# Style-conditioned state-space scan layer followed by multi-head attention

A Trainium2 kernel in raw Bass, and a series of changes to it. Each change is traced through the code, then its result is given.

The kernel works in stages that pass data through DRAM tensors and shared SBUF tensors: `front` and `projections` prepare the inputs, `scan` runs the recurrence, and `back` applies the gate, the output projection, a normalisation and attention. `scan` runs 64 blocks of `TB` = 8 time steps, with buffers doubled by the block's parity `par`: the sync engine loads `x_rows`, `b_rows`, `ac` and `dx`, gpsimd masks `b_rows` and builds `c_cols`, the tensor engine forms `bx_ps` and `y_ps`, the vector engine advances and clips `state` and adds `dx`, and the scalar engine stores `y`. Within a stage, order between engines comes from counting semaphores; `y_done`, `y_added`, `raw_ready` and `clipped` start at a bias that opening memsets give them, so that the first blocks need no special case. `back` runs 16 quads of four batch entries, and each of its steps finishes the previous quad (`before`) and opens the next (`now`). The helper `reached` leaves out a wait whose count is a plain integer of zero or less.

## The inputs

The reference program's inputs, by name, type and shape:

~~~text
x: float32 [64, 128, 512]
cond_2048: float32 [64, 1024]
L0_cond_W_in: float32 [2048, 512]
L0_cond_W_conv: float32 [1024, 1, 4]
L0_cond_b_conv: float32 [1024]
L0_cond_ln_g: float32 [1024]
L0_cond_ln_b: float32 [1024]
L0_cond_W_xproj: float32 [48, 1024]
L0_cond_W_dt: float32 [16, 16]
L0_cond_b_dt: float32 [16]
L0_cond_A_log: float32 [16]
L0_cond_D: float32 [1024]
L0_cond_W_out: float32 [512, 1024]
L1_cond_q_weight: float32 [512, 512]
L1_cond_k_weight: float32 [512, 512]
L1_cond_v_weight: float32 [512, 512]
L1_cond_w_weight: float32 [512, 512]
L1_cond_u_weight: float32 [512, 512]
~~~

## The kernel

This version passes the check below. Parts that the changes do not touch are left out, as marked.

~~~python
from contextlib import ExitStack
import concourse.bass as bass
from concourse import mybir
F32 = mybir.dt.float32
BF16 = mybir.dt.bfloat16
ALU = mybir.AluOpType
ACT = mybir.ActivationFunctionType
AX_X = mybir.AxisListType.X
P = 128
NB, S, D, DI, NS = 64, 128, 512, 1024, 16
NP = 3 * NS
NQ = NB // 4
KC, DC = D // P, DI // P
GB = P // NS
NG = NB // GB
HALF = NB // 2
GH = NG // 2
TB = 8
NTB = S // TB
PAIRS = [(0, 0), (0, 1), (0, 2), (1, 0), (1, 1), (2, 0)]
KR = GB * len(PAIRS)
NH, HD = 16, 32
LN_EPS, DC_EPS = 1e-5, 1e-8
CLIP = 10.0
class Memory:
    def __init__(self, nc, ctx, prefix):
        self.nc, self.ctx, self.prefix = nc, ctx, prefix
    def sb(self, name, shape, dtype=F32):
        return self.ctx.enter_context(self.nc.sbuf_tensor(self.prefix + name, shape, dtype))
    def ps(self, name, shape):
        return self.ctx.enter_context(self.nc.psum_tensor(self.prefix + name, shape, F32))
    def sem(self, name):
        return self.ctx.enter_context(self.nc.semaphore(self.prefix + name))
def reached(engine, semaphore, value):
    if not (isinstance(value, int) and value <= 0):
        engine.wait_ge(semaphore, value)
def over(ap, shape):
    return ap.to_broadcast(shape)
# ... lines 39 to 59 left out
        def _(sp):
            for out, src in [(wx[:], d["Wx"]), (lng[:], d["ln_g"]), (lnb[:], d["ln_b"]),
                             (k["ident"][:], d["ident"]), (k["bdt"][:], d["b_dt"]), (k["alog"][:], d["A_log"]),
                             (k["blockdt"][:], d["W_dt"]),
                             (k["head_mask"][:], d["head_mask"]), (k["pick_mask"][:], d["pick_mask"]),
                             (k["conv_w"][:], d["conv_w"]), (k["conv_b"][:], d["conv_b"]),
                             (k["temb"][:], d["temb"])]:
                sp.dma_start(out, src).then_inc(loaded, 16)
            for i, w in enumerate(weights):
                reached(sp, sq_ready, i - 1)
                sp.dma_start(weight[:, i % 2], w).then_inc(w_loaded[i % 2], 16)
        @block.scalar
        def _(act):
            act.wait_ge(loaded, 16 * n_loads)
            nc.scalar.activation(style_sq[:], style[:], ACT.Square).then_inc(style_ready, 1)
            for i in range(5):
                act.wait_ge(w_loaded[i % 2], 16 * (i // 2 + 1))
                reached(act, sums_ready, i)
                nc.scalar.activation(squared[:], weight[:, i % 2], ACT.Square).then_inc(sq_ready, 1)
            act.wait_ge(biased, 5)
            nc.scalar.activation(dc[:], dc[:], ACT.Sqrt).then_inc(dc_rooted, 1)
        @block.tensor
        def _(pe):
            pe.wait_ge(style_ready, 1)
            for i in range(5):
                pe.wait_ge(sq_ready, i + 1)
                reached(pe, biased, i - 1)
                half = KC * (i >= 3)
                for o in range(KC):
                    for c in range(KC):
                        mm = pe.matmul(sums[i % 2][:, o], squared[:, c, o * P:(o + 1) * P], style_sq[:, half + c],
                                       start=c == 0, stop=c == KC - 1)
                mm.then_inc(sums_ready, 1)
            pe.wait_ge(dve, 3)
            for i, w in enumerate((k["wxg"], wxb)):
                for c in range(DC):
                    mm = pe.matmul(fold[:, i], ones[:], w[:, c], start=c == 0, stop=c == DC - 1)
            mm.then_inc(fold_ready, 1)
        @block.vector
        def _(dv):
            nc.vector.memset(ones[:], 1.0).then_inc(dve, 1)
            dv.wait_ge(loaded, 16 * n_loads)
            nc.vector.tensor_tensor(k["wxg"][:], wx[:], over(lng[:].unsqueeze(2), [P, DC, NP]), ALU.mult).then_inc(dve, 1)
            nc.vector.tensor_tensor(wxb[:], wx[:], over(lnb[:].unsqueeze(2), [P, DC, NP]), ALU.mult).then_inc(dve, 1)
            for i in range(5):
                dv.wait_ge(sums_ready, i + 1)
                nc.vector.tensor_scalar(dc[:, i], sums[i % 2][:], DC_EPS, None, ALU.add).then_inc(biased, 1)
            dv.wait_ge(fold_ready, 1)
            nc.vector.tensor_copy(k["fold"][:], fold[:]).then_inc(dve, 1)
            dv.wait_ge(dc_rooted, 1)
            nc.vector.reciprocal(dc[:], dc[:]).then_inc(dve, 1)
            dv.wait_ge(dve, 5)
            nc.vector.scalar_tensor_tensor(out=k["scales"][:, 0], in0=dc[:, 0], scalar=float(HD) ** -0.5,
                                           in1=dc[:, 1], op0=ALU.mult, op1=ALU.mult).then_inc(dve, 1)
            nc.vector.tensor_tensor(k["scales"][:, 1], dc[:, 2], style[:, KC:2 * KC], ALU.mult).then_inc(dve, 1)
            nc.vector.tensor_copy(k["scales"][:, 2:4], dc[:, 3:5]).then_inc(dve, 1)
            for i, value in enumerate((-0.5, 0.5, -1.0)):
                nc.vector.memset(k["powers"][:, i:i + 1], value).then_inc(dve, 1)
def front(nc, d, k):
    with ExitStack() as ctx:
# ... lines 120 to 148 left out
        block = ctx.enter_context(nc.Block())
        def quads(engine, step):
            step(0, 0, True, False, False)
            step(1, 1, True, True, False)
            with engine.Fori(0, NQ // 2 - 2) as j:
                step(2 * j + 2, 0, True, True, True)
                step(2 * j + 3, 1, True, True, True)
            step(NQ - 2, 0, True, True, True)
            step(NQ - 1, 1, True, True, True)
            step(NQ, 0, False, True, True)
# ... lines 159 to 173 left out
            def step(q, par, main, nat, late):
                if main:
                    reached(sp, xr_ready, DC * q)
                    if not (isinstance(q, int) and q == NQ - 1):
                        sp.dma_start(xT[:, 1 - par], d["xT"][bass.ds(q + 1, 1)].rearrange("o p c n -> (o p) c n")).then_inc(x_loaded[1 - par], 16)
                for b in range(4):
                    if nat and (late or b > 0):
                        store(4 * q + b - 5, (b + 1) % 2, b)
# ... lines 182 to 187 left out
        def _(pe):
            pe.wait_ge(consts, 64)
            def inner(q, par, c):
                n = DC * q + c
                if c == 0:
                    pe.wait_ge(x_loaded[par], 8 * q + 16 if par == 0 else 8 * q + 8)
                reached(pe, xp_ready, n - 3)
                for i in range(KC):
# ... lines 196 to 212 left out
            def step(q, par, main, nat, late):
                for b in range(4):
                    if main:
                        inner(q, par, 2 * b)
                        inner(q, par, 2 * b + 1)
                    if nat:
                        natural(q - 1, 1 - par, b)
            quads(pe, step)
        @block.vector
        def _(dv):
# ... lines 223 to 232 left out
            def taps(n, c):
                dv.wait_ge(tap_ready, n + 1)
                for i in range(1, 4):
                    if i > 1:
                        dv.wait_ge(conv_step, 2 * n + i - 1)
                    op = nc.vector.scalar_tensor_tensor(out=conv[:, c % 2], in0=padded[:, c % 2, :, i:i + S], scalar=k["conv_w"][:, c, i:i + 1],
                                                        in1=conv[:, c % 2], op0=ALU.mult, op1=ALU.add)
                    op.then_inc(conv_step if i < 3 else conv_ready, 1)
            def moment(n, b):
                u = b % 2
# ... lines 243 to 256 left out
            def step(q, par, main, nat, late):
                for b in range(4):
                    for c in (2 * b, 2 * b + 1):
                        if main:
                            add_temb(q, par, c)
                        if (main or c == 0) and not (isinstance(q, int) and q == 0 and c == 0):
                            taps(DC * q + c - 1, (c - 1) % DC)
                    if nat:
                        moment(4 * q + b - 4, b)
                        if late or b > 0:
                            split(4 * q + b - 5, (b + 1) % 2)
                        if b == 0 and late:
                            dv.wait_ge(proj_ready, 4 * q - 4)
                            nc.vector.tensor_copy(k["proj"][:, bass.ds(4 * q - 8, 4)], proj_ps[:, :, 0:NP]).then_inc(proj_taken, 1)
                            dv.wait_ge(sq_done, 4 * q - 4)
                            nc.vector.tensor_copy(k["stats"][:, bass.ds(4 * q - 8, 4)], stats[:, par]).then_inc(taken, 1)
# ... lines 273 to 300 left out
            def step(q, par, main, nat, late):
                for b in range(4):
                    for c in (2 * b, 2 * b + 1):
                        if main:
                            tap0(q, c)
                        if (main or c == 0) and not (isinstance(q, int) and q == 0 and c == 0):
                            n = DC * q + c - 1
                            act.wait_ge(conv_ready, n + 1)
                            sc = (c - 1) % DC
                            spar = par if c > 0 else 1 - par
                            if sc == 0:
                                reached(act, proj_ready, 4 * q - 4)
                            nc.scalar.activation(xc[:, spar, sc], conv[:, sc % 2].rearrange("p b t -> p (b t)"), ACT.Silu).then_inc(silu_ready, 1)
                    if nat:
                        if b == 0:
                            reached(act, taken, q - 2)
                        normalise(4 * q + b - 4, 1 - par, b)
                        if late or b > 0:
                            split(4 * q + b - 5, (b + 1) % 2, 1 - par if b > 0 else par, (b - 1) % 4)
            quads(act, step)
            split(NB - 1, 1, 1, 3)
        @block.gpsimd
        def _(pool):
            pool.wait_ge(consts, 64)
            def gains(n, u):
                pool.wait_ge(xhat_ready, n + 1)
                nc.gpsimd.tensor_tensor(xn[:, u], xn[:, u], rows[:, 0], ALU.mult).then_inc(xn_step, 1)
                pool.wait_ge(xn_step, n + 1)
                nc.gpsimd.tensor_tensor(xn[:, u], xn[:, u], rows[:, 1], ALU.add).then_inc(xn_ready, 1)
                pool.wait_ge(xn_ready, n + 1)
                reached(pool, dx_out[u], 8 * n - 8 * u)
                nc.gpsimd.tensor_tensor(dx[:, u], xn[:, u], rows[:, 2], ALU.mult).then_inc(dx_ready, 1)
            def step(q, par, main, nat, late):
                for b in range(4):
                    if nat:
                        n = 4 * q + b - 4
                        pool.wait_ge(mom_ready, n + 1)
                        if b == 0:
                            reached(pool, taken, q - 2)
                        nc.gpsimd.tensor_tensor(stats[:, 1 - par, b, 0:1], var[:, b % 2], k["powers"][:, 0:1], ALU.pow).then_inc(rs_step, 1)
                        pool.wait_ge(rs_step, 2 * n + 1)
                        nc.gpsimd.tensor_tensor(stats[:, 1 - par, b, 1:2], moments[:, b % 2, 0:1], stats[:, 1 - par, b, 0:1], ALU.mult).then_inc(rs_step, 1)
                        pool.wait_ge(rs_step, 2 * n + 2)
                        nc.gpsimd.tensor_tensor(stats[:, 1 - par, b, 1:2], stats[:, 1 - par, b, 1:2], k["powers"][:, 2:3], ALU.mult).then_inc(rs_ready, 1)
                        gains(n, b % 2)
            quads(pool, step)
def projections(nc, d, k):
    with ExitStack() as ctx:
# ... lines 349 to 369 left out
        def _(dv):
# ... lines 371 to 387 left out
            for i in range(3):
                rest = flat if i == 0 else b_rest[:, i - 1].rearrange("p b s -> p (b s)")
                op = nc.vector.tensor_copy(b_parts[:, i], rest)
                if i == 2:
                    op.then_inc(split, 1)
                else:
                    chained(op)
                    chained(nc.vector.tensor_tensor(b_rest[:, i].rearrange("p b s -> p (b s)"), rest, b_parts[:, i], ALU.subtract))
# ... lines 396 to 398 left out
            for g in range(NG):
                nc.vector.tensor_copy(chunks[:, g // GH, :, 1, g % GH], cT_ps[:, g].rearrange("p (n t) -> p n t", t=TB))
            dv.wait_ge(tanh_a, 1)
            chained(nc.vector.tensor_scalar(minus_a[:], k["alog"][:], -0.01, None, ALU.mult))
            dv.wait_ge(tanh_ready, 2)
            for g in range(NG):
                op = nc.vector.tensor_scalar(chunks[:, g // GH, :, 0, g % GH], dtT[:, g * S:(g + 1) * S].rearrange("p (n t) -> p n t", t=TB),
                                             minus_a[:], 1.0, ALU.mult, ALU.add)
            chained(op)
            nc.vector.memset(chunks[:, :, 0, 0, :, 0:1], 0.0).then_inc(chunks_ready, 1)
        @block.gpsimd
        def _(pool):
            pool.wait_ge(capped, 1)
            nc.gpsimd.tensor_tensor(half[:], norm[:], over(k["powers"][:, 1:2], [P, NB]), ALU.pow).then_inc(rooted, 1)
        @block.tensor
        def _(pe):
            for i, (src, ps, turned) in enumerate(((dt_all, dtT_ps, turned_dt), (c_all, cT_ps, turned_c))):
                pe.wait_ge(natural, i + 1)
                for g in range(NG):
                    mm = pe.transpose(ps[:, g], src[:, g * P:(g + 1) * P], k["ident"][:])
                mm.then_inc(turned, 1)
            pe.wait_ge(dtT_ready, 1)
            for i in range(2):
                pe.matmul(dt_ps[:, i * 512:(i + 1) * 512], k["blockdt"][:], dtT[:, i * 512:(i + 1) * 512],
                          start=True, stop=True).then_inc(dt_ready, 1)
        @block.scalar
        def _(act):
            nc.scalar.activation(k["alog"][:], k["alog"][:], ACT.Tanh).then_inc(tanh_a, 1)
            act.wait_ge(dt_ready, 2)
            for i in range(2):
                nc.scalar.activation(dtT[:, i * 512:(i + 1) * 512], dt_ps[:, i * 512:(i + 1) * 512], ACT.Tanh,
                                     bias=k["bdt"][:]).then_inc(tanh_ready, 1)
        @block.sync
        def _(sp):
            sp.wait_ge(split, 1)
            for i in range(3):
                sp.dma_start(d["bparts"][i].rearrange("g t c -> t g c"), b_parts[:, i].rearrange("t (g c) -> t g c", c=P)).then_inc(b_out, 16)
            sp.wait_ge(chunks_ready, 1)
            for h in range(2):
                sp.dma_start(d["chunks"][h].rearrange("n p c -> p n c"), chunks[:, h].rearrange("p n a g t -> p n (a g t)")).then_inc(chunk_out, 16)
            sp.wait_ge(b_out, 48)
            sp.wait_ge(chunk_out, 32)
def scan(nc, d, k):
    with ExitStack() as ctx:
        m = Memory(nc, ctx, "sc_")
        x_rows = m.sb("x_rows", [KR, 2, GH, TB * 512], BF16)
        b_rows = m.sb("b_rows", [KR, 2, GH, TB, P], BF16)
        mask = m.sb("mask", [KR, P], BF16)
        ac = m.sb("ac", [P, 2, 2, GH, TB])
        c_cols = m.sb("c_cols", [P, 2, GH, TB, 32])
        state = m.sb("state", [P, 2, GH, 512])
        raw = m.sb("raw", [P, GH, 512])
        dx = m.sb("dx", [P, 2, 2, 512])
        y = m.sb("y", [P, 2, 512])
        bx_ps = [m.ps(f"bx_ps{g}", [P, 512]) for g in range(GH)]
        y_ps = [m.ps(f"y_ps{i}", [P, 512]) for i in range(2)]
        sem = m.sem
        x_loaded, b_loaded, ac_loaded, dx_loaded = ([sem(f"{n}{i}") for i in range(2)] for n in ("x_loaded", "b_loaded", "ac_loaded", "dx_loaded"))
        b_masked, c_ready, bx_ready, raw_ready, clipped, y_done, y_added = (sem("b_masked"), sem("c_ready"), sem("bx_ready"),
            sem("raw_ready"), sem("clipped"), sem("y_done"), sem("y_added"))
        y_out = [sem("y_out0"), sem("y_out1")]
        mask_ready = sem("mask_ready")
        Y_BIAS, ADD_BIAS = TB, 2
        block = ctx.enter_context(nc.Block())
        def blocks(engine, step):
            for hb in range(2):
                with engine.Fori(0, 2) as dh:
                    with engine.Fori(0, NTB // 2) as j:
                        for par in range(2):
                            step(hb, dh, j, par, hb * 2 * NTB + dh * NTB + 2 * j + par)
        @block.sync
        def _(sp):
            def step(hb, dh, j, par, n):
                sp.wait_ge(y_done, TB * n)
                b0 = hb * HALF
                for i, (px, pb) in enumerate(PAIRS):
                    rows = slice(GB * i, GB * (i + 1))
                    src = d["xparts"][px, bass.ds(dh, 1), b0:b0 + HALF, bass.ds(2 * TB * j + TB * par, TB)]
                    sp.dma_start(x_rows[rows, par], src.rearrange("o (g b) t c -> (o b) g (t c)", b=GB)).then_inc(x_loaded[par], 16)
                    src = d["bparts"][pb:pb + 1, hb * GH:(hb + 1) * GH, bass.ds(2 * TB * j + TB * par, TB)]
                    sp.dma_start(b_rows[rows, par].rearrange("b g t c -> b g (t c)"),
                                 over(src.rearrange("o g t c -> o g (t c)"), [GB, GH, TB * P])).then_inc(b_loaded[par], 16)
                sp.dma_start(ac[:, par].rearrange("p a g t -> p (a g t)"),
                             d["chunks"][hb, bass.ds(2 * j + par, 1)].rearrange("o p c -> (o p) c")).then_inc(ac_loaded[par], 16)
                sp.wait_ge(y_added, 2 * n)
                for u in range(2):
                    src = d["dx"][b0:b0 + HALF, bass.ds(2 * TB * j + TB * par + 4 * u, 4), bass.ds(512 * dh, 512)]
                    sp.dma_start(dx[:, par, u], src).then_inc(dx_loaded[par], 16)
            blocks(sp, step)
        @block.gpsimd
        def _(pool):
            pool.wait_ge(mask_ready, 1)
            def step(hb, dh, j, par, n):
                jj = hb * NTB + dh * (NTB // 2) + j
                pool.wait_ge(b_loaded[par], 96 * jj + 96)
                for g in range(GH):
                    op = nc.gpsimd.tensor_tensor(b_rows[:, par, g], b_rows[:, par, g], over(mask[:].unsqueeze(1), [KR, TB, P]), ALU.mult)
                op.then_inc(b_masked, 1)
                pool.wait_ge(ac_loaded[par], 16 * jj + 16)
                pool.wait_ge(y_done, TB * n)
                for g in range(GH):
                    for u in range(2):
                        op = nc.gpsimd.tensor_tensor(c_cols[:, par, g, 4 * u:4 * u + 4], k["head_mask"][:],
                                                     over(ac[:, par, 1, g, 4 * u:4 * u + 4].unsqueeze(2), [P, 4, 32]), ALU.mult)
                op.then_inc(c_ready, 1)
            blocks(pool, step)
        @block.tensor
        def _(pe):
            def step(hb, dh, j, par, n):
                jj = hb * NTB + dh * (NTB // 2) + j
                pe.wait_ge(x_loaded[par], 96 * jj + 96)
                pe.wait_ge(b_masked, n + 1)
                def drive(t):
                    for g in range(GH):
                        pe.wait_ge(raw_ready, GH * TB * n + GH * t + g + 1)
                        pe.matmul(bx_ps[g][:], b_rows[:, par, g, t], x_rows[:, par, g, t * 512:(t + 1) * 512],
                                  start=True, stop=True).then_inc(bx_ready, 1)
                def read(t):
                    if t % 4 == 0:
                        pe.wait_ge(y_added, 2 * n + t // 4 + 1)
                    pe.wait_ge(clipped, GH * TB * n + GH * (t + 1) + GH)
                    for g in range(GH):
                        mm = pe.matmul(y_ps[t // 4][32 * g:32 * g + 32, :], c_cols[:, par, g, t], state[:, t % 2, g],
                                       start=t % 4 == 0, stop=t % 4 == 3)
                    mm.then_inc(y_done, 1)
                drive(0)
                pe.wait_ge(c_ready, n + 1)
                for t in range(TB):
                    if t < TB - 1:
                        drive(t + 1)
                    read(t)
            blocks(pe, step)
        @block.vector
        def _(dv):
            nc.vector.memset(state[:, 0], 0.0).then_inc(y_done, Y_BIAS)
            nc.vector.memset(y[:], 0.0).then_inc(y_added, ADD_BIAS)
            nc.vector.memset(raw[:], 0.0).then_inc(raw_ready, GH)
            nc.vector.tensor_copy(mask[:], k["pick_mask"][:]).then_inc(mask_ready, 1)
            nc.vector.memset(state[:, 1], 0.0).then_inc(clipped, GH)
            def step(hb, dh, j, par, n):
                jj = hb * NTB + dh * (NTB // 2) + j
                dv.wait_ge(ac_loaded[par], 16 * jj + 16)
                def advance(t, g):
                    at = GH * TB * n + GH * t + g
                    dv.wait_ge(bx_ready, at + 1)
                    dv.wait_ge(clipped, at + 1)
                    nc.vector.scalar_tensor_tensor(out=raw[:, g], in0=state[:, (t + 1) % 2, g], scalar=ac[:, par, 0, g, t:t + 1],
                                                   in1=bx_ps[g][:], op0=ALU.mult, op1=ALU.add).then_inc(raw_ready, 1)
                def clip(t, g):
                    at = GH * TB * n + GH * t + g
                    dv.wait_ge(raw_ready, at + 1 + GH)
                    if g == 0:
                        dv.wait_ge(y_done, TB * n + t + Y_BIAS - 1)
                    nc.vector.tensor_scalar(state[:, t % 2, g], raw[:, g], CLIP, -CLIP, ALU.min, ALU.max).then_inc(clipped, 1)
                def add(u):
                    dv.wait_ge(y_done, TB * n + 4 * u + 4 + Y_BIAS)
                    dv.wait_ge(dx_loaded[par], 32 * jj + 32)
                    reached(dv, y_out[u], 16 * n)
                    nc.vector.tensor_tensor(y[:, u], y_ps[u][:], dx[:, par, u], ALU.add).then_inc(y_added, 1)
                for t in range(TB):
                    advance(t, 0)
                    for g in range(1, GH):
                        advance(t, g)
                        clip(t, g - 1)
                    clip(t, GH - 1)
                    if t == 4:
                        add(0)
                add(1)
            blocks(dv, step)
        @block.scalar
        def _(act):
            def step(hb, dh, j, par, n):
                b0 = hb * HALF
                for u in range(2):
                    act.wait_ge(y_added, 2 * n + u + 1 + ADD_BIAS)
                    dst = d["y"][b0:b0 + HALF, bass.ds(2 * TB * j + TB * par + 4 * u, 4), bass.ds(512 * dh, 512)]
                    act.dma_start(dst, y[:, u]).then_inc(y_out[u], 16)
            blocks(act, step)
            for u in range(2):
                act.wait_ge(y_out[u], 16 * 4 * NTB)
def back(nc, d, k):
    with ExitStack() as ctx:
        m = Memory(nc, ctx, "ba_")
        wgate, wout = m.sb("wgate", [P, KC, DI]), m.sb("wout", [P, DC, D])
        wq, wk, wv, ww, wu = (m.sb(n, [P, KC, D]) for n in ("wq", "wk", "wv", "ww", "wu"))
        xT = m.sb("xT", [P, KC, 4 * S])
        y = m.sb("y", [P, 4, DI])
        gate = m.sb("gate", [P, 2, 4 * S])
        z = m.sb("z", [P, DC, 4 * S])
        probs = z[:, 0:4]
        probsT = z[:, 4:8]
        x_in, style, xs = m.sb("x_in", [P, 2, D]), m.sb("style", [P, 2, D]), m.sb("xs", [P, 2, D])
        x2 = m.sb("x2", [P, 4, D])
        nT = m.sb("nT", [P, KC, 4 * S])
        qT, kT, vT, oT = (m.sb(n, [P, KC, 4 * S]) for n in ("qT", "kT", "vT", "oT"))
# ... lines 594 to 599 left out
        scale_wu = m.sb("scale_wu", [P, 2, KC, 4])
        bn, moments, var, norm = m.sb("bn", [P, 2, 6]), m.sb("moments", [P, 2, 2]), m.sb("var", [P, 2, 1]), m.sb("norm", [P, 2, 2])
        largest, pause = m.sb("largest", [P, 4, 4]), m.sb("pause", [P, 1])
        main = [m.ps(f"main{i}", [P, 512]) for i in range(2)]
        side = [m.ps(f"side{i}", [P, 4, S]) for i in range(2)]
        scores = m.ps("scores", [P, 4, 4, S])
        names = """consts x_loaded y_loaded gate_ready silu_done yT_ready z_done wo_ready x2_done xs_ready bn_step mom_ready
            rs_step rs_ready n_ready nT_ready nT_copied v_ready v_copied vT_ready vT_done q_ready q_done k_ready k_copied s_ready
            max_done sub_done exp_done pT_ready pT_copied o_ready rec_done o_done w_ready u_ready fw_done fu_done f_done fT_ready
            out_done scaled ones_ready""".split()
        s = {n: m.sem(n) for n in names}
        xin_loaded, style_loaded, stored = ([m.sem(f"{n}{i}") for i in range(2)] for n in ("xin_loaded", "style_loaded", "stored"))
        block = ctx.enter_context(nc.Block())
        def quads(engine, step):
            step(0, True, False)
            with engine.Fori(1, NQ) as q:
                step(q, True, True)
            step(NQ, False, True)
        def quad_slice(q):
            return bass.ds(4 * q, 4)
        @block.sync
        def _(sp):
            for w, name in ((wout, "Wout"), (wq, "Wq"), (wk, "Wk"), (wv, "Wv"), (ww, "Ww"), (wu, "Wu")):
                sp.dma_start(w[:], d[name]).then_inc(s["consts"], 16)
            sp.dma_start(wgate[:], d["Win"][:, :, DI:2 * DI]).then_inc(s["consts"], 16)
            def step(q, now, before):
                if now:
                    reached(sp, s["gate_ready"], DC * q)
                    sp.dma_start(xT[:], d["xT"][bass.ds(q, 1)].rearrange("o p c n -> (o p) c n")).then_inc(s["x_loaded"], 16)
                    reached(sp, s["yT_ready"], DC * q)
                    sp.dma_start(y[:], d["y"][quad_slice(q)].rearrange("b t c -> t b c")).then_inc(s["y_loaded"], 16)
                    for b in range(4):
                        reached(sp, s["x2_done"], 4 * q + b - 1)
                        sp.dma_start(x_in[:, b % 2], d["x"][bass.ds(4 * q + b, 1)].rearrange("o t c -> (o t) c")).then_inc(xin_loaded[b % 2], 16)
                        reached(sp, s["xs_ready"], 4 * q + b - 1)
                        sp.dma_start(style[:, b % 2], over(d["style_rows"][bass.ds(4 * q + b, 1), 0:D], [P, D])).then_inc(style_loaded[b % 2], 16)
            quads(sp, step)
        @block.gpsimd
        def _(pool):
            def step(q, now, before):
                if now:
                    for b in range(4):
                        n, u = 4 * q + b, b % 2
                        pool.wait_ge(s["mom_ready"], n + 1)
                        reached(pool, s["n_ready"], n - 1)
                        nc.gpsimd.tensor_tensor(norm[:, u, 0:1], var[:, u], k["powers"][:, 0:1], ALU.pow).then_inc(s["rs_step"], 1)
                        pool.wait_ge(s["rs_step"], 2 * n + 1)
                        nc.gpsimd.tensor_tensor(norm[:, u, 1:2], moments[:, u, 0:1], norm[:, u, 0:1], ALU.mult).then_inc(s["rs_step"], 1)
                        pool.wait_ge(s["rs_step"], 2 * n + 2)
                        nc.gpsimd.tensor_tensor(norm[:, u, 1:2], norm[:, u, 1:2], k["powers"][:, 2:3], ALU.mult).then_inc(s["rs_ready"], 1)
                if before:
                    for b in range(4):
                        pool.wait_ge(s["out_done"], 4 * q - 3 + b)
                        pool.dma_start(d["out"][bass.ds(4 * q - 4 + b, 1)].rearrange("o t c -> (o t) c"), result[:, b % 2]).then_inc(stored[b % 2], 16)
            def ordered(q, now, before):
                step(q, False, before)
                step(q, now, False)
            quads(pool, ordered)
            for u in range(2):
                pool.wait_ge(stored[u], 16 * NB // 2)
        @block.tensor
        def _(pe):
# ... lines 662 to 674 left out
            def last_products(q):
                reached(pe, s["o_done"], 4 * q)
                for c in range(KC):
                    reached(pe, s["fw_done"], 4 * q - 4 + c)
# ... lines 679 to 682 left out
                for b in range(4):
                    reached(pe, s["out_done"], 4 * q - 4 + b - 1 if b >= 2 else 0)
                    for c in range(KC):
                        mm = pe.transpose(main[b % 2][:, c * P:(c + 1) * P], nT[:, c, b * S:(b + 1) * S], k["ident"][:])
                    mm.then_inc(s["fT_ready"], 1)
            def turn_norm(q, b):
                pe.wait_ge(s["n_ready"], 4 * q + b + 1)
                reached(pe, s["nT_copied"], 4 * q + b - 1 if b >= 2 else 0)
                for c in range(KC):
                    mm = pe.transpose(side[b % 2][:, c], xs[:, b % 2, c * P:(c + 1) * P], k["ident"][:])
                mm.then_inc(s["nT_ready"], 1)
            def v_rows(q, b):
                pe.wait_ge(s["nT_copied"], 4 * q + b + 1)
                if b < 2:
                    pe.wait_ge(s["x2_done"], 4 * q + b + 3)
                else:
                    pe.wait_ge(s["v_copied"], 4 * q + b - 1)
                products(main[b % 2][:], lambda i: nT[:, i, b * S:(b + 1) * S], lambda i: wv[:, i], "v_ready")
# ... lines 701 to 705 left out
            def q_chunk(q, c):
                reached(pe, s["v_copied"], 4 * q + 4)
                reached(pe, s["q_done"], 4 * q + c - 1 if c >= 2 else 0)
                products(main[c % 2][:], lambda i: wq[:, i, c * P:(c + 1) * P], lambda i: nT[:, i], "q_ready")
            def k_chunk(q, c):
                pe.wait_ge(s["q_done"], 4 * q + min(c, 1) + 3)
                reached(pe, s["k_copied"], 4 * q + c - 1 if c >= 2 else 0)
                products(main[c % 2][:], lambda i: wk[:, i, c * P:(c + 1) * P], lambda i: nT[:, i], "k_ready")
            def score(q, b):
# ... lines 715 to 731 left out
            def mix(q, b):
# ... lines 733 to 735 left out
                else:
                    pe.wait_ge(s["o_done"], 4 * q + b)
                for i in range(4):
                    for out, lhs in ((side[0], None), (side[1], ones)):
                        for j in range(4):
                            h = 4 * i + j
                            mm = pe.matmul(out[32 * j:32 * j + 32, i], ones[:] if lhs is not None else v[:, b, h * HD:(h + 1) * HD],
                                           probsT[:, i, j * S:(j + 1) * S], start=True, stop=True)
                mm.then_inc(s["o_ready"], 1)
            def step(q, now, before):
                if now:
                    pe.wait_ge(s["x_loaded"], 16 * q + 16)
                    pe.wait_ge(s["y_loaded"], 16 * q + 16)
                    reached(pe, s["pT_copied"], 16 * q)
                    reached(pe, s["o_done"], 4 * q)
                    for c in range(DC):
                        gate_chunk(q, c)
# ... lines 753 to 756 left out
                if now:
                    pe.wait_ge(s["z_done"], DC * q + DC)
                    for b in range(4):
                        reached(pe, s["x2_done"], 4 * q + b - 1 if b >= 2 else 0)
                        products(main[b % 2][:], lambda i: z[:, i, b * S:(b + 1) * S], lambda i: wout[:, i], "wo_ready", DC)
                    turn_norm(q, 0)
# ... lines 763 to 786 left out
        def _(act):
            def step(q, now, before):
# ... lines 789 to 798 left out
                def copy_norm(b):
                    act.wait_ge(s["nT_ready"], 4 * q + b + 1)
                    if b == 0:
                        reached(act, s["fT_ready"], 4 * q)
                    nc.scalar.activation(nT[:, :, b * S:(b + 1) * S], side[b % 2][:], ACT.Copy).then_inc(s["nT_copied"], 1)
                def copy_v(b):
                    act.wait_ge(s["v_ready"], 4 * q + b + 1)
                    nc.scalar.activation(v[:, b], main[b % 2][:], ACT.Copy).then_inc(s["v_copied"], 1)
# ... lines 807 to 822 left out
                    act.wait_ge(s["sub_done"], 4 * q + b + 1)
                    nc.scalar.activation(probs, probs, ACT.Exp).then_inc(s["exp_done"], 1)
                    for i in range(4):
                        act.wait_ge(s["pT_ready"], 16 * q + 4 * b + i + 1)
                        if i == 0:
                            reached(act, s["o_ready"], 4 * q + b)
                        nc.scalar.activation(probsT[:, i], main[i % 2][:], ACT.Copy).then_inc(s["pT_copied"], 1)
            quads(act, step)
        @block.vector
        def _(dv):
            nc.vector.memset(ones[:], 1.0).then_inc(s["ones_ready"], 1)
            def step(q, now, before):
                if before:
                    nc.vector.tensor_copy(scale_wu[:], k["scales"][:, 2:4, :, bass.ds(4 * q - 4, 4)]).then_inc(s["scaled"], 1)
                if now:
                    reached(dv, s["o_done"], 4 * q)
                    nc.vector.tensor_copy(scale[:, 0:2], k["scales"][:, 0:2, :, quad_slice(q)]).then_inc(s["scaled"], 1)
                    for c in range(DC):
                        dv.wait_ge(s["silu_done"], DC * q + c + 1)
                        dv.wait_ge(s["yT_ready"], DC * q + c + 1)
                        if c == 0:
                            reached(dv, s["o_ready"], 4 * q)
                        nc.vector.tensor_tensor(z[:, c], side[c % 2][:].rearrange("p b t -> p (b t)"), gate[:, c % 2], ALU.mult).then_inc(s["z_done"], 1)
                if before:
                    dv.wait_ge(s["scaled"], 2 * q)
                    for c in range(KC):
                        n = 4 * q - 4 + c
                        r = nT[:, c].rearrange("p (b t) -> p b t", b=4)
                        dv.wait_ge(s["w_ready"], n + 1)
                        nc.vector.tensor_tensor(r, main[0][:].rearrange("p (b t) -> p b t", b=4),
                                                over(scale_wu[:, 0, c].unsqueeze(2), [P, 4, S]), ALU.mult).then_inc(s["fw_done"], 1)
# ... lines 854 to 858 left out
                        nc.vector.tensor_tensor(nT[:, c], nT[:, c], fu[:], ALU.add).then_inc(s["f_done"], 1)
                    for b in range(4):
                        n = 4 * q - 4 + b
                        dv.wait_ge(s["fT_ready"], n + 1)
                        reached(dv, stored[b % 2], 32 * (q - 1) + 16 * (b // 2))
                        nc.vector.tensor_tensor(result[:, b % 2], main[b % 2][:], x2[:, b], ALU.add).then_inc(s["out_done"], 1)
                if not now:
                    return
                for b in range(4):
                    n, u = 4 * q + b, b % 2
                    dv.wait_ge(s["wo_ready"], n + 1)
                    dv.wait_ge(xin_loaded[u], 32 * q + 16 * (b // 2) + 16)
                    nc.vector.tensor_tensor(x2[:, b], main[u][:], x_in[:, u], ALU.add).then_inc(s["x2_done"], 1)
                    dv.wait_ge(s["x2_done"], n + 1)
                    dv.wait_ge(style_loaded[u], 32 * q + 16 * (b // 2) + 16)
                    reached(dv, s["nT_ready"], n - 1)
                    nc.vector.tensor_tensor(xs[:, u], x2[:, b], style[:, u], ALU.mult).then_inc(s["xs_ready"], 1)
                    dv.wait_ge(s["xs_ready"], n + 1)
                    nc.vector.bn_stats(bn[:, u], xs[:, u]).then_inc(s["bn_step"], 1)
                    reached(dv, s["rs_ready"], n - 1)
                    dv.wait_ge(s["bn_step"], 2 * n + 1)
                    nc.vector.memset(pause[:], 0.0)
                    nc.vector.bn_aggr(moments[:, u], bn[:, u]).then_inc(s["bn_step"], 1)
                    dv.wait_ge(s["bn_step"], 2 * n + 2)
                    nc.vector.tensor_scalar(var[:, u], moments[:, u, 1:2], LN_EPS, None, ALU.add).then_inc(s["mom_ready"], 1)
                def scale_v(b):
                    dv.wait_ge(s["vT_ready"], 4 * q + b + 1)
                    nc.vector.tensor_tensor(vT[:, :, b * S:(b + 1) * S], scores[:, b], over(scale[:, 1, :, b:b + 1], [P, KC, S]),
                                            ALU.mult).then_inc(s["vT_done"], 1)
                def scale_q(c):
                    dv.wait_ge(s["q_ready"], 4 * q + c + 1)
# ... lines 890 to 899 left out
                def most(b):
                    dv.wait_ge(s["s_ready"], 4 * q + b + 1)
                    nc.vector.tensor_reduce(largest[:], scores[:], AX_X, ALU.max).then_inc(s["max_done"], 1)
                def subtract(b):
                    dv.wait_ge(s["max_done"], 4 * q + b + 1)
                    if b == 0:
                        dv.wait_ge(s["wo_ready"], 4 * q + 4)
                    else:
                        dv.wait_ge(s["pT_ready"], 16 * q + 4 * b)
                    nc.vector.tensor_tensor(probs.rearrange("p j (i t) -> p (j i) t", i=4), scores[:].rearrange("p j i t -> p (j i) t"),
                                            over(largest[:].rearrange("p j i -> p (j i)").unsqueeze(2), [P, 16, S]), ALU.subtract).then_inc(s["sub_done"], 1)
                def output(b):
# ... lines 912 to 915 left out
                    for i in range(KC):
                        op = nc.vector.scalar_tensor_tensor(out=oT[:, i, b * S:(b + 1) * S], in0=side[0][:, i], scalar=scale[:, 1, i, b:b + 1],
                                                            in1=recip[:, i], op0=ALU.mult, op1=ALU.mult)
                    op.then_inc(s["o_done"], 1)
                most(0)
                subtract(0)
# ... lines 922 to 927 left out
def program(nc, d):
    with ExitStack() as ctx:
        m = Memory(nc, ctx, "")
        k = {"ident": m.sb("ident", [P, P]), "powers": m.sb("powers", [P, 3]), "scales": m.sb("scales", [P, 4, KC, NB])}
        with ExitStack() as ctx2:
            m = Memory(nc, ctx2, "")
            k["head_mask"] = m.sb("head_mask", [P, 4, 32])
            k["pick_mask"] = m.sb("pick_mask", [KR, P])
            with ExitStack() as ctx3:
                m = Memory(nc, ctx3, "")
                for name, shape in (("temb", [P, DC, NB]), ("conv_w", [P, DC, 4]), ("conv_b", [P, DC]), ("bdt", [P, 1]), ("alog", [P, 1]),
# ... lines 939 to 946 left out
def kernel(x, cond_2048, L0_cond_W_in, L0_cond_W_conv, L0_cond_b_conv, L0_cond_ln_g, L0_cond_ln_b, L0_cond_W_xproj, L0_cond_W_dt,
           L0_cond_b_dt, L0_cond_A_log, L0_cond_D, L0_cond_W_out, L1_cond_q_weight, L1_cond_k_weight, L1_cond_v_weight,
           L1_cond_w_weight, L1_cond_u_weight):
    import concourse.bacc as bacc
    import numpy as np
    from concourse.bass_utils import run_bass_kernel_spmd
    def chunked(a):
        a = np.asarray(a)
        return a.reshape(a.shape[0] // P, P, -1).transpose(1, 0, 2)
# ... lines 956 to 964 left out
    arrays = {
        "x": x,
        "xT": x.reshape(NQ, 4, S, KC, P).transpose(0, 4, 3, 1, 2).reshape(NQ, P, KC, 4 * S),
        "temb": chunked(np.asarray(cond_2048).T),
        "style_rows": cond_2048,
# ... lines 970 to 979 left out
        "b_dt": np.tile(np.asarray(L0_cond_b_dt), GB).reshape(P, 1),
        "A_log": np.tile(np.asarray(L0_cond_A_log), GB).reshape(P, 1),
# ... lines 982 to 993 left out
    for name, a in arrays.items():
        a = np.ascontiguousarray(a)
        fed[f"in_{name}"] = a
        d[name] = nc.dram_tensor(f"in_{name}", a.shape, mybir.dt.from_np(a.dtype), kind="ExternalInput").ap()
    d["xparts"] = nc.dram_tensor("xparts", (3, 2, NB, S, 512), BF16, kind="Internal").ap()
    d["bparts"] = nc.dram_tensor("bparts", (3, NG, S, P), BF16, kind="Internal").ap()
    d["chunks"] = nc.dram_tensor("chunks", (2, NTB, P, 2 * GH * TB), F32, kind="Internal").ap()
    d["dx"] = nc.dram_tensor("dx", (NB, S, DI), F32, kind="Internal").ap()
    d["y"] = nc.dram_tensor("y", (NB, S, DI), F32, kind="Internal").ap()
    d["out"] = nc.dram_tensor("out", (NB, S, D), F32, kind="ExternalOutput").ap()
# ... lines 1004 to 1007 left out
~~~

## The check

Each version is built for the chip and then run in the instruction-level simulator with its race detector on. The run must end, and the outputs must be finite and agree with the reference within bounds. A version can fail by a data race (a PSUM bank conflict among them), a semaphore race, a deadlock, NaN or inf, wrong values, a read of memory that it has not written, or a refusal by the build. The simulator fills memory that was never written with NaN and refuses most reads of bytes that still belong to an earlier tile.

## Change 1, to the kernel above

~~~diff
--- before.py
+++ after.py
@@ -458,7 +458,7 @@
             sem("raw_ready"), sem("clipped"), sem("y_done"), sem("y_added"))
         y_out = [sem("y_out0"), sem("y_out1")]
         mask_ready = sem("mask_ready")
-        Y_BIAS, ADD_BIAS = TB, 2
+        Y_BIAS, ADD_BIAS, OUT_BIAS = TB + 1, 3, 16
         block = ctx.enter_context(nc.Block())
         def blocks(engine, step):
             for hb in range(2):
@@ -469,7 +469,7 @@
         @block.sync
         def _(sp):
             def step(hb, dh, j, par, n):
-                sp.wait_ge(y_done, TB * n)
+                sp.wait_ge(y_done, TB * n + 1)
                 b0 = hb * HALF
                 for i, (px, pb) in enumerate(PAIRS):
                     rows = slice(GB * i, GB * (i + 1))
@@ -480,7 +480,7 @@
                                  over(src.rearrange("o g t c -> o g (t c)"), [GB, GH, TB * P])).then_inc(b_loaded[par], 16)
                 sp.dma_start(ac[:, par].rearrange("p a g t -> p (a g t)"),
                              d["chunks"][hb, bass.ds(2 * j + par, 1)].rearrange("o p c -> (o p) c")).then_inc(ac_loaded[par], 16)
-                sp.wait_ge(y_added, 2 * n)
+                sp.wait_ge(y_added, 2 * n + 1)
                 for u in range(2):
                     src = d["dx"][b0:b0 + HALF, bass.ds(2 * TB * j + TB * par + 4 * u, 4), bass.ds(512 * dh, 512)]
                     sp.dma_start(dx[:, par, u], src).then_inc(dx_loaded[par], 16)
@@ -495,7 +495,7 @@
                     op = nc.gpsimd.tensor_tensor(b_rows[:, par, g], b_rows[:, par, g], over(mask[:].unsqueeze(1), [KR, TB, P]), ALU.mult)
                 op.then_inc(b_masked, 1)
                 pool.wait_ge(ac_loaded[par], 16 * jj + 16)
-                pool.wait_ge(y_done, TB * n)
+                pool.wait_ge(y_done, TB * n + 1)
                 for g in range(GH):
                     for u in range(2):
                         op = nc.gpsimd.tensor_tensor(c_cols[:, par, g, 4 * u:4 * u + 4], k["head_mask"][:],
@@ -515,7 +515,7 @@
                                   start=True, stop=True).then_inc(bx_ready, 1)
                 def read(t):
                     if t % 4 == 0:
-                        pe.wait_ge(y_added, 2 * n + t // 4 + 1)
+                        pe.wait_ge(y_added, 2 * n + t // 4 + 2)
                     pe.wait_ge(clipped, GH * TB * n + GH * (t + 1) + GH)
                     for g in range(GH):
                         mm = pe.matmul(y_ps[t // 4][32 * g:32 * g + 32, :], c_cols[:, par, g, t], state[:, t % 2, g],
@@ -532,6 +532,8 @@
         def _(dv):
             nc.vector.memset(state[:, 0], 0.0).then_inc(y_done, Y_BIAS)
             nc.vector.memset(y[:], 0.0).then_inc(y_added, ADD_BIAS)
+            for u in range(2):
+                nc.vector.memset(raw[:, u], 0.0).then_inc(y_out[u], OUT_BIAS)
             nc.vector.memset(raw[:], 0.0).then_inc(raw_ready, GH)
             nc.vector.tensor_copy(mask[:], k["pick_mask"][:]).then_inc(mask_ready, 1)
             nc.vector.memset(state[:, 1], 0.0).then_inc(clipped, GH)
@@ -553,7 +555,7 @@
                 def add(u):
                     dv.wait_ge(y_done, TB * n + 4 * u + 4 + Y_BIAS)
                     dv.wait_ge(dx_loaded[par], 32 * jj + 32)
-                    reached(dv, y_out[u], 16 * n)
+                    dv.wait_ge(y_out[u], 16 * n + OUT_BIAS)
                     nc.vector.tensor_tensor(y[:, u], y_ps[u][:], dx[:, par, u], ALU.add).then_inc(y_added, 1)
                 for t in range(TB):
                     advance(t, 0)
@@ -575,7 +577,7 @@
                     act.dma_start(dst, y[:, u]).then_inc(y_out[u], 16)
             blocks(act, step)
             for u in range(2):
-                act.wait_ge(y_out[u], 16 * 4 * NTB)
+                act.wait_ge(y_out[u], 16 * 4 * NTB + OUT_BIAS)
 def back(nc, d, k):
     with ExitStack() as ctx:
         m = Memory(nc, ctx, "ba_")
@@ -612,7 +614,8 @@
         block = ctx.enter_context(nc.Block())
         def quads(engine, step):
             step(0, True, False)
-            with engine.Fori(1, NQ) as q:
+            step(1, True, True)
+            with engine.Fori(2, NQ) as q:
                 step(q, True, True)
             step(NQ, False, True)
         def quad_slice(q):
~~~

The change raises `Y_BIAS` and `ADD_BIAS` by one with the waits on `y_done` and `y_added`, starts `y_out` at 16 through two memsets of `raw[:, u]` before the full memset of `raw`, and peels `step(1, True, True)` in `back`. Two things are to be checked: whether the overlapping memsets of `raw` are ordered, and whether every `y_out` wait counts the same stores as before.

`nc.vector.memset(raw[:, u], 0.0).then_inc(y_out[u], OUT_BIAS)` runs for `u` = 0 and 1 and writes groups 0 and 1 of the `GH` = 4 groups of `raw`. The next line, `nc.vector.memset(raw[:], 0.0).then_inc(raw_ready, GH)`, writes all four groups, so groups 0 and 1 are written twice. The first two memsets signal only `y_out`, and the vector engine first waits on `y_out` in `add`, long after. No `wait_ge` stands between the three memsets, so the full memset rewrites `raw[:, 0]` with nothing that orders it behind the first write.

This is a write-after-write race under the check's detector. All of these memsets store 0.0, so a chip would be left with the same bytes in any order; only the check's rule is broken.

Each `y_out[u]` now starts at 16, and each store adds 16. `dv.wait_ge(y_out[u], 16 * n + OUT_BIAS)` therefore still means n stores, and the closing wait for 16 * 64 + 16 = 1040 still means all 64. Those counts hold, so the overlapping memsets alone decide.

Verdict: it fails with a data race.

Result: the version failed with a data race.

~~~text
RaceCondition: Single-core race (core 0)
WRITE(sc_raw) without proper synchronization with prior op WRITE(sc_raw) which is DVE instruction #1045, but this WRITE is only synchronized with DVE instructions through #1042.
Prior Instruction I-5084 : DVE Memset out=[dt.float32@sc_raw_set:[[2048, 128], [1, 512]]] mode=Const constant=0  update:S[sc_y_out0]+=16
Current Instruction I-5086 : DVE Memset out=[dt.float32@sc_raw_set:[[2048, 128], [1, 2048]]] mode=Const constant=0  update:S[sc_raw_ready]+=4
~~~

## Change 2, to the kernel above

~~~diff
--- before.py
+++ after.py
@@ -515,7 +515,7 @@
                                   start=True, stop=True).then_inc(bx_ready, 1)
                 def read(t):
                     if t % 4 == 0:
-                        pe.wait_ge(y_added, 2 * n + t // 4 + 1)
+                        pe.wait_ge(y_added, 2 * n + t // 4 + 2)
                     pe.wait_ge(clipped, GH * TB * n + GH * (t + 1) + GH)
                     for g in range(GH):
                         mm = pe.matmul(y_ps[t // 4][32 * g:32 * g + 32, :], c_cols[:, par, g, t], state[:, t % 2, g],
~~~

The change raises by one the `y_added` count that the tensor engine's `read(t)` waits for at `t % 4 == 0` in `scan`. Two things are to be checked: whether the `add` that brings `y_added` to the new count can run without the `read(t)` that waits for it, and whether each `y_ps[t // 4]` is restarted only after its previous sum has been added.

`y_added` starts at `ADD_BIAS` = 2 and gains one per `add`. At `t` = 0 the new count `2 * n + 2` means 2n adds, the last being `add(1)` of block n-1. It waits for the eight reads of block n-1, which the tensor engine issues before block n. At `t` = 4 the count `2 * n + 3` means 2n + 1 adds, the last being `add(0)` of block n. It needs reads 0 to 3 of block n, that block's `dx`, and the n earlier stores of `y[:, 0]`. It follows `clip(4, 3)` on the vector engine; the clips of `t` = 4 need reads only through `t` = 2, and `drive(4)` is issued before `read(3)`. Neither add needs the read that waits for it, so no circle forms.

`start=t % 4 == 0` restarts `y_ps[0]` at `t` = 0 and `y_ps[1]` at `t` = 4. Their sums from block n-1 are consumed by adds number 2n - 1 and 2n. The waits demand 2n and 2n + 1 adds, one more than each restart requires, so both sums have been read.

Verdict: it passes the check.

Result: the version passed the check.

## Change 3, on top of change 2

~~~diff
--- before.py
+++ after.py
@@ -458,7 +458,7 @@
             sem("raw_ready"), sem("clipped"), sem("y_done"), sem("y_added"))
         y_out = [sem("y_out0"), sem("y_out1")]
         mask_ready = sem("mask_ready")
-        Y_BIAS, ADD_BIAS = TB, 2
+        Y_BIAS, ADD_BIAS, OUT_BIAS = TB + 1, 3, 16
         block = ctx.enter_context(nc.Block())
         def blocks(engine, step):
             for hb in range(2):
@@ -469,7 +469,7 @@
         @block.sync
         def _(sp):
             def step(hb, dh, j, par, n):
-                sp.wait_ge(y_done, TB * n)
+                sp.wait_ge(y_done, TB * n + 1)
                 b0 = hb * HALF
                 for i, (px, pb) in enumerate(PAIRS):
                     rows = slice(GB * i, GB * (i + 1))
@@ -495,7 +495,7 @@
                     op = nc.gpsimd.tensor_tensor(b_rows[:, par, g], b_rows[:, par, g], over(mask[:].unsqueeze(1), [KR, TB, P]), ALU.mult)
                 op.then_inc(b_masked, 1)
                 pool.wait_ge(ac_loaded[par], 16 * jj + 16)
-                pool.wait_ge(y_done, TB * n)
+                pool.wait_ge(y_done, TB * n + 1)
                 for g in range(GH):
                     for u in range(2):
                         op = nc.gpsimd.tensor_tensor(c_cols[:, par, g, 4 * u:4 * u + 4], k["head_mask"][:],
@@ -532,7 +532,9 @@
         def _(dv):
             nc.vector.memset(state[:, 0], 0.0).then_inc(y_done, Y_BIAS)
             nc.vector.memset(y[:], 0.0).then_inc(y_added, ADD_BIAS)
-            nc.vector.memset(raw[:], 0.0).then_inc(raw_ready, GH)
+            for u in range(2):
+                nc.vector.memset(raw[:, u], 0.0).then_inc(y_out[u], OUT_BIAS)
+            nc.vector.memset(raw[:, 2:GH], 0.0).then_inc(raw_ready, GH)
             nc.vector.tensor_copy(mask[:], k["pick_mask"][:]).then_inc(mask_ready, 1)
             nc.vector.memset(state[:, 1], 0.0).then_inc(clipped, GH)
             def step(hb, dh, j, par, n):
@@ -553,7 +555,7 @@
                 def add(u):
                     dv.wait_ge(y_done, TB * n + 4 * u + 4 + Y_BIAS)
                     dv.wait_ge(dx_loaded[par], 32 * jj + 32)
-                    reached(dv, y_out[u], 16 * n)
+                    dv.wait_ge(y_out[u], 16 * n + OUT_BIAS)
                     nc.vector.tensor_tensor(y[:, u], y_ps[u][:], dx[:, par, u], ALU.add).then_inc(y_added, 1)
                 for t in range(TB):
                     advance(t, 0)
@@ -575,7 +577,7 @@
                     act.dma_start(dst, y[:, u]).then_inc(y_out[u], 16)
             blocks(act, step)
             for u in range(2):
-                act.wait_ge(y_out[u], 16 * 4 * NTB)
+                act.wait_ge(y_out[u], 16 * 4 * NTB + OUT_BIAS)
 def back(nc, d, k):
     with ExitStack() as ctx:
         m = Memory(nc, ctx, "ba_")
@@ -612,7 +614,8 @@
         block = ctx.enter_context(nc.Block())
         def quads(engine, step):
             step(0, True, False)
-            with engine.Fori(1, NQ) as q:
+            step(1, True, True)
+            with engine.Fori(2, NQ) as q:
                 step(q, True, True)
             step(NQ, False, True)
         def quad_slice(q):
~~~

The change raises `Y_BIAS` and `ADD_BIAS` by one with several waits, starts `y_out` at `OUT_BIAS` through memsets of `raw[:, u]`, clears the rest of `raw` separately, and peels one step in `back`. Two things are to be checked: whether `raw` is cleared without unordered writes, and whether the sync engine's `y_added` wait keeps `dx[:, par]` intact until both earlier `add` calls have read it.

The memsets of `raw[:, u]` for `u` = 0 and 1 and of `raw[:, 2:GH]` name groups 0, 1 and 2 to 3, so each group is written once. `advance(0, 0)` of block 0 waits for `clipped`, whose first increments come from the memset of `state[:, 1]`, queued behind all three. VectorE's queue is strict FIFO by the Trainium skill's PSUM page, so that increment covers the clears, and `raw` is in order.

`y_added` now starts at 3, while the sync engine still has `sp.wait_ge(y_added, 2 * n)`. That is 2n - 3 adds, whereas blocks 0 to n-2 make 2n - 2. At n = 2, which refills `dx[:, 0]`, the count 4 is the bias 3 plus `add(0)` of block 0. The earlier wait on `y_done` asks for 17, the bias 9 plus the eight reads of block 0, and `add(1)` of block 0 itself waits for 17 before it starts.

Both are released by the same read. The load of `dx[:, 0, 1]` can thus write while `add(1)` reads those bytes: a data race, which on a chip could mix block 2's values into block 0's output.

Verdict: it fails with a data race.

Result: the version failed with a data race.

~~~text
RaceCondition: Single-core race (core 0)
WRITE(sc_dx) without proper synchronization with prior op READ(sc_dx) which is DVE instruction #1115, but this WRITE is only synchronized with DVE instructions through #1114. The current op is SDMA packets on HWDGE queue of SP (qSPDynamicHW) engines 0,1,2,3,4,5,6,7,8,9,10,11,12,13,14,15 (#534 on engine 0).
Prior Instruction I-5383 : DVE TensorTensor wait:S[sc_y_out1]>=R[DVE_tmp_5283] out=[dt.float32@sc_y_set+512:[[1024, 128], [1, 512]]] in=[dt.float32@sc_y_ps1_set:[[512, 128], [1, 512]], dt.float32@sc_dx_set+512:[[2048, 128], [1, 512]]] op=AluOpType.add  update:S[sc_y_added]++1
[cut]
~~~

## Change 4, to the kernel above

~~~diff
--- before.py
+++ after.py
@@ -469,7 +469,7 @@
         @block.sync
         def _(sp):
             def step(hb, dh, j, par, n):
-                sp.wait_ge(y_done, TB * n)
+                sp.wait_ge(y_done, TB * n + 1)
                 b0 = hb * HALF
                 for i, (px, pb) in enumerate(PAIRS):
                     rows = slice(GB * i, GB * (i + 1))
~~~

The change raises by one the `y_done` count that the sync engine waits for before it loads a block in `scan`. Two things are to be checked: whether the matmuls that bring `y_done` to `TB * n + 1` depend on no load issued after that wait, and whether `x_rows`, `b_rows` and `ac` of parity `par` have been fully read when they are refilled.

`y_done` starts at `Y_BIAS` = 8 and gains one per `read(t)`. The count `TB * n + 1` therefore means 8(n - 1) + 1 reads, the last being `read(0)` of block n-1. That read needs `x_loaded`, `b_masked`, `c_ready` and the `ac` values of block n-1, all fed by loads that the sync engine issued in its step n-1. The adds queued ahead on the vector engine belong to block n-2 and use that block's `dx`. For n = 0 the count 1 is below the bias. No load behind the wait is needed.

The buffers of parity `par` last held block n-2, and 8(n - 1) reads include its `read(7)`. `drive(7)` is issued before `read(7)`, and the TensorE page of the Trainium skill has matmuls complete in program order, so `x_rows` and `b_rows` have been read. `read(7)` also waits for all 32 clips of its block, and each `clip` waits for its `advance`, the reader of `ac`. gpsimd's reads of `ac` precede `c_ready`, which the tensor engine awaited. Every refill follows its readers.

Verdict: it passes the check.

Result: the version passed the check.

## Change 5, to the kernel above

~~~diff
--- before.py
+++ after.py
@@ -480,7 +480,7 @@
                                  over(src.rearrange("o g t c -> o g (t c)"), [GB, GH, TB * P])).then_inc(b_loaded[par], 16)
                 sp.dma_start(ac[:, par].rearrange("p a g t -> p (a g t)"),
                              d["chunks"][hb, bass.ds(2 * j + par, 1)].rearrange("o p c -> (o p) c")).then_inc(ac_loaded[par], 16)
-                sp.wait_ge(y_added, 2 * n)
+                sp.wait_ge(y_added, 2 * n + 1)
                 for u in range(2):
                     src = d["dx"][b0:b0 + HALF, bass.ds(2 * TB * j + TB * par + 4 * u, 4), bass.ds(512 * dh, 512)]
                     sp.dma_start(dx[:, par, u], src).then_inc(dx_loaded[par], 16)
~~~

The change raises by one the `y_added` count that the sync engine waits for before it loads `dx[:, par]` in `scan`. Two things are to be checked: whether the `add` that brings `y_added` to `2 * n + 1` needs no load queued behind that wait, and whether both halves of `dx[:, par]` have been read when they are refilled.

`y_added` starts at `ADD_BIAS` = 2 and gains one per `add`, two per block. The count `2 * n + 1` means 2n - 1 adds, the last being `add(0)` of block n-1. It waits for four reads of block n-1, for that block's `dx_loaded`, and for the stores of `y[:, 0]` from blocks before it. The sync engine issued every load of block n-1, `dx` included, in its step n-1, ahead of this wait. The loads of `x_rows`, `b_rows` and `ac` for block n also stand ahead of it. For n = 0 the count 1 is below the bias of 2. Nothing that `add(0)` of block n-1 uses is queued behind the wait.

`dx[:, par]` was last filled for block n-2. Its halves are read by `add(0)` and `add(1)` of that block, which are adds number 2n - 3 and 2n - 2. The increment `.then_inc(y_added, 1)` sits on the add itself, so it marks the end of the read. A wait for 2n - 1 adds covers both numbers, and both halves are free when the two loads are issued.

Verdict: it passes the check.

Result: the version passed the check.

## Change 6, to the kernel above

~~~diff
--- before.py
+++ after.py
@@ -495,7 +495,7 @@
                     op = nc.gpsimd.tensor_tensor(b_rows[:, par, g], b_rows[:, par, g], over(mask[:].unsqueeze(1), [KR, TB, P]), ALU.mult)
                 op.then_inc(b_masked, 1)
                 pool.wait_ge(ac_loaded[par], 16 * jj + 16)
-                pool.wait_ge(y_done, TB * n)
+                pool.wait_ge(y_done, TB * n + 1)
                 for g in range(GH):
                     for u in range(2):
                         op = nc.gpsimd.tensor_tensor(c_cols[:, par, g, 4 * u:4 * u + 4], k["head_mask"][:],
~~~

The change raises by one the `y_done` count that the gpsimd engine waits for before it writes `c_cols[:, par]` in `scan`. Two things are to be checked: whether `read` can bring `y_done` to `TB * n + 1` without the `c_ready` increment behind that wait, and whether `c_cols[:, par]` is rewritten only after the earlier block's matmuls have read it.

`y_done` starts at `Y_BIAS` = 8, so `TB * n + 1` means 8(n - 1) + 1 reads, up to `read(0)` of block n-1. In that block's tensor step, `pe.wait_ge(c_ready, n + 1)` with the block's own number asks for n increments of `c_ready`, and the n-th comes at the end of gpsimd's step n-1. The `b_masked` count it needs is likewise n, given in gpsimd's step n-1. gpsimd reaches the changed wait only in step n, after both. At n = 0 the count 1 is below the bias. `read(0)` of block n-1 therefore never depends on the `c_ready` increment behind the wait.

`c_cols[:, par]` last served block n-2, whose eight reads take `c_cols[:, par, g, t]` as their stationary operand. Each `read(t)` puts `mm.then_inc(y_done, 1)` on the last of its four matmuls, and matmuls complete in program order by the Trainium skill's TensorE page. Blocks 0 to n-2 give 8(n - 1) increments above the bias. The wait asks for one more, so every one of those matmuls has read its columns before the rewrite.

Verdict: it passes the check.

Result: the version passed the check.

## Change 7, to the kernel above

~~~diff
--- before.py
+++ after.py
@@ -835,7 +835,6 @@
                 if before:
                     nc.vector.tensor_copy(scale_wu[:], k["scales"][:, 2:4, :, bass.ds(4 * q - 4, 4)]).then_inc(s["scaled"], 1)
                 if now:
-                    reached(dv, s["o_done"], 4 * q)
                     nc.vector.tensor_copy(scale[:, 0:2], k["scales"][:, 0:2, :, quad_slice(q)]).then_inc(s["scaled"], 1)
                     for c in range(DC):
                         dv.wait_ge(s["silu_done"], DC * q + c + 1)
~~~

The change removes the vector engine's wait on `o_done` before it copies the next quad's values into `scale[:, 0:2]` in `back`. Two things are to be checked: whether every earlier read of `scale`, those in `output(b)` included, is ordered before that copy, and whether the later writes to `z`, which shares its bytes with `probs` and `probsT`, are ordered by the waits that remain.

`output(b)` issues, for each `i`, a `scalar_tensor_tensor` with `scalar=scale[:, 1, i, b:b + 1]`, and only the last of the four carries `op.then_inc(s["o_done"], 1)`. Four batch entries make four increments per quad, so a count of `4 * q` stands for every such read of all earlier quads. The next vector step opens with the copy into `scale_wu` and then the copy into `scale[:, 0:2]`. With the `o_done` line gone, no wait stands from `def step` down to that second copy. It rewrites `scale[:, 1]` with nothing that orders it after the reads in `output(3)` of the previous quad, which is a write-after-read race.

The vector queue is strict FIFO by the Trainium skill's PSUM page, and the `scale_wu` copy lies between, so a chip would very likely have loaded those scalars already. What is broken is the check's rule.

The writes to `z[:, c]` keep `reached(dv, s["o_ready"], 4 * q)` at `c == 0`. `o_ready` is incremented by the last matmul of `mix`, which reads `probsT`, so `z` still waits for that reader. The fault lies at `scale`.

Verdict: it fails with a data race.

Result: the version failed with a data race.

~~~text
RaceCondition: Single-core race (core 0)
WRITE(ba_scale) without proper synchronization with prior op READ(ba_scale) which is DVE instruction #5338, but this WRITE is only synchronized with DVE instructions through #5337.
Prior Instruction I-8297 : DVE TensorScalarPtr wait:S[ba_rec_done]>=4 out=[dt.float32@ba_oT_set+384:[[2048, 128], [1, 128]]] in=[dt.float32@ba_side0_set:[[512, 128], [1, 128]], dt.float32@ba_scale_set+19:[[64, 128], [1, 1]], dt.float32@ba_recip_set:[[512, 128], [1, 128]]] op0=AluOpType.mult reverse0=False op1=AluOpType.mult reverse1=False apply_transpose=False is_tensor_scalar_addr=False is_scalar_tensor_tensor=True is_tensor_tensor_scan=False negate_second_output=False 
[cut]
~~~

## Change 8, on top of change 4

~~~diff
--- before.py
+++ after.py
@@ -458,7 +458,7 @@
             sem("raw_ready"), sem("clipped"), sem("y_done"), sem("y_added"))
         y_out = [sem("y_out0"), sem("y_out1")]
         mask_ready = sem("mask_ready")
-        Y_BIAS, ADD_BIAS = TB, 2
+        Y_BIAS, ADD_BIAS, OUT_BIAS = TB + 1, 3, 16
         block = ctx.enter_context(nc.Block())
         def blocks(engine, step):
             for hb in range(2):
@@ -480,7 +480,7 @@
                                  over(src.rearrange("o g t c -> o g (t c)"), [GB, GH, TB * P])).then_inc(b_loaded[par], 16)
                 sp.dma_start(ac[:, par].rearrange("p a g t -> p (a g t)"),
                              d["chunks"][hb, bass.ds(2 * j + par, 1)].rearrange("o p c -> (o p) c")).then_inc(ac_loaded[par], 16)
-                sp.wait_ge(y_added, 2 * n)
+                sp.wait_ge(y_added, 2 * n + 1)
                 for u in range(2):
                     src = d["dx"][b0:b0 + HALF, bass.ds(2 * TB * j + TB * par + 4 * u, 4), bass.ds(512 * dh, 512)]
                     sp.dma_start(dx[:, par, u], src).then_inc(dx_loaded[par], 16)
@@ -495,7 +495,7 @@
                     op = nc.gpsimd.tensor_tensor(b_rows[:, par, g], b_rows[:, par, g], over(mask[:].unsqueeze(1), [KR, TB, P]), ALU.mult)
                 op.then_inc(b_masked, 1)
                 pool.wait_ge(ac_loaded[par], 16 * jj + 16)
-                pool.wait_ge(y_done, TB * n)
+                pool.wait_ge(y_done, TB * n + 1)
                 for g in range(GH):
                     for u in range(2):
                         op = nc.gpsimd.tensor_tensor(c_cols[:, par, g, 4 * u:4 * u + 4], k["head_mask"][:],
@@ -515,7 +515,7 @@
                                   start=True, stop=True).then_inc(bx_ready, 1)
                 def read(t):
                     if t % 4 == 0:
-                        pe.wait_ge(y_added, 2 * n + t // 4 + 1)
+                        pe.wait_ge(y_added, 2 * n + t // 4 + 2)
                     pe.wait_ge(clipped, GH * TB * n + GH * (t + 1) + GH)
                     for g in range(GH):
                         mm = pe.matmul(y_ps[t // 4][32 * g:32 * g + 32, :], c_cols[:, par, g, t], state[:, t % 2, g],
@@ -532,7 +532,9 @@
         def _(dv):
             nc.vector.memset(state[:, 0], 0.0).then_inc(y_done, Y_BIAS)
             nc.vector.memset(y[:], 0.0).then_inc(y_added, ADD_BIAS)
-            nc.vector.memset(raw[:], 0.0).then_inc(raw_ready, GH)
+            for u in range(2):
+                nc.vector.memset(raw[:, u], 0.0).then_inc(y_out[u], OUT_BIAS)
+            nc.vector.memset(raw[:, 2:GH], 0.0).then_inc(raw_ready, GH)
             nc.vector.tensor_copy(mask[:], k["pick_mask"][:]).then_inc(mask_ready, 1)
             nc.vector.memset(state[:, 1], 0.0).then_inc(clipped, GH)
             def step(hb, dh, j, par, n):
@@ -553,7 +555,7 @@
                 def add(u):
                     dv.wait_ge(y_done, TB * n + 4 * u + 4 + Y_BIAS)
                     dv.wait_ge(dx_loaded[par], 32 * jj + 32)
-                    reached(dv, y_out[u], 16 * n)
+                    dv.wait_ge(y_out[u], 16 * n + OUT_BIAS)
                     nc.vector.tensor_tensor(y[:, u], y_ps[u][:], dx[:, par, u], ALU.add).then_inc(y_added, 1)
                 for t in range(TB):
                     advance(t, 0)
@@ -575,7 +577,7 @@
                     act.dma_start(dst, y[:, u]).then_inc(y_out[u], 16)
             blocks(act, step)
             for u in range(2):
-                act.wait_ge(y_out[u], 16 * 4 * NTB)
+                act.wait_ge(y_out[u], 16 * 4 * NTB + OUT_BIAS)
 def back(nc, d, k):
     with ExitStack() as ctx:
         m = Memory(nc, ctx, "ba_")
~~~

The change raises `Y_BIAS` and `ADD_BIAS` by one with the remaining waits on `y_done` and `y_added`, starts `y_out` at `OUT_BIAS` through memsets of `raw[:, u]`, and clears `raw[:, 2:GH]` separately. Two things are to be checked: whether each wait still stands for the same completed work, and whether the clears of `raw[:, 0]` and `raw[:, 1]` are ordered before `advance` writes there.

`Y_BIAS` is now 9, `ADD_BIAS` 3 and `OUT_BIAS` 16. The sync and gpsimd waits for `TB * n + 1` mean 8(n - 1) reads, all of blocks 0 to n-2. `sp.wait_ge(y_added, 2 * n + 1)` means 2n - 2 adds, so both adds of block n-2 have read `dx[:, par]`. The tensor engine's `2 * n + t // 4 + 2` means 2n - 1 adds at `t` = 0 and 2n at `t` = 4, which are the adds that emptied `y_ps[0]` and `y_ps[1]`. `clip`, `add` and the stores carry the bias by name. A wait on `y_out` for `16 * n + OUT_BIAS` means n stores, and the last one, 1040, means all 64. Each count stands for the required work.

The three memsets of `raw` cover groups 0, 1 and 2 to 3 without overlap. `advance(0, 0)` of block 0 waits for `clipped` >= 1, which the memset of `state[:, 1]` first supplies, and that memset is queued behind all three. VectorE's queue is strict FIFO by the Trainium skill's PSUM page, so the same increment covers the clears.

Verdict: it passes the check.

Result: the version passed the check.

## Change 9, on top of change 8

~~~diff
--- before.py
+++ after.py
@@ -614,7 +614,8 @@
         block = ctx.enter_context(nc.Block())
         def quads(engine, step):
             step(0, True, False)
-            with engine.Fori(1, NQ) as q:
+            step(1, True, True)
+            with engine.Fori(2, NQ) as q:
                 step(q, True, True)
             step(NQ, False, True)
         def quad_slice(q):
~~~

The change peels `step(1, True, True)` out of the loop in `quads` of `back`, so that `Fori` starts at 2. Two things are to be checked: whether each `reached` wait in the peeled step, such as those on `stored` and `fw_done`, asks for the count the loop would have asked for, and whether every engine still runs each quad once and in the same order.

In the peeled call `q` is the plain integer 1. `reached(dv, stored[b % 2], 32 * (q - 1) + 16 * (b // 2))` gives 0, 0, 16, 16, and `reached(pe, s["fw_done"], 4 * q - 4 + c)` gives 0 to 3. `reached` drops only the zeros, and in the loop those were waits for 0, met at once. `reached(pe, s["o_done"], 4 * q)` stays a wait for 4, and `dv.wait_ge(s["scaled"], 2 * q)` a wait for 2, which is one copy in step 0 and the `scale_wu` copy of step 1. `bass.ds(4 * q - 4, 4)` starts at 0 and `quad_slice(1)` at 4. Each count and slice equals the loop's.

`quads` now runs step 0, step 1, the loop over 2 to 15, and step `NQ` = 16, where before it ran 0, the loop over 1 to 15, and 16. The flags for 1 are `True, True`, as in the loop. `quads` is shared, so an engine that calls it gets 17 steps in the same order. gpsimd's stores occur in steps 1 to 16, four each, 64 in all, which its closing wait of 512 per buffer requires.

Verdict: it passes the check.

Result: the version passed the check.

## Change 10, on top of change 8

~~~diff
--- before.py
+++ after.py
@@ -495,7 +495,7 @@
                     op = nc.gpsimd.tensor_tensor(b_rows[:, par, g], b_rows[:, par, g], over(mask[:].unsqueeze(1), [KR, TB, P]), ALU.mult)
                 op.then_inc(b_masked, 1)
                 pool.wait_ge(ac_loaded[par], 16 * jj + 16)
-                pool.wait_ge(y_done, TB * n + 1)
+                pool.wait_ge(y_done, TB * n)
                 for g in range(GH):
                     for u in range(2):
                         op = nc.gpsimd.tensor_tensor(c_cols[:, par, g, 4 * u:4 * u + 4], k["head_mask"][:],
@@ -614,7 +614,8 @@
         block = ctx.enter_context(nc.Block())
         def quads(engine, step):
             step(0, True, False)
-            with engine.Fori(1, NQ) as q:
+            step(1, True, True)
+            with engine.Fori(2, NQ) as q:
                 step(q, True, True)
             step(NQ, False, True)
         def quad_slice(q):
~~~

The change lowers by one the `y_done` count that the gpsimd engine waits for before it writes `c_cols[:, par]`, and peels `step(1, True, True)` from the loop in `back`. Two things are to be checked: whether `c_cols[:, par]` is rewritten only after every `read` of the block two steps earlier, and whether the peeled step asks for the same counts and slices as the loop.

`Y_BIAS` is 9 in the version it starts from, so `pool.wait_ge(y_done, TB * n)` now means 8n - 9 reads, one fewer than the 8n - 8 of blocks 0 to n-2. The write to `c_cols[:, par]` also stands behind `pool.wait_ge(ac_loaded[par], 16 * jj + 16)`. With `jj` = n // 2 and one load of 16 per block of that parity, this count includes the load of `ac` for block n. The sync engine issues that load only after `sp.wait_ge(y_done, TB * n + 1)`, which means 8(n - 1) reads; at n = 2 it is 17, the bias 9 plus the eight reads of block 0. The order is thus `read(7)` of block n-2, the sync wait, the `ac` load, `ac_loaded`, then the rewrite. Every read of `c_cols[:, par]` comes first.

In the peeled step `q` is 1. The positive counts, such as 4 for `4 * q` on `o_done` and 16 on `stored` at `b` = 2, are those of loop pass 1. Counts of 0 are left out by `reached`, and a wait for 0 never held anything. `bass.ds(4 * q - 4, 4)` starts at 0 in either form.

Verdict: it passes the check.

Result: the version passed the check.
